# A change to a kernel

A Trainium2 kernel in Tile for eight cores. Each change is traced through the code before it is run; then its result is given, and at the end why.

## The inputs

From the reference program:

~~~python
kernel_name = 'mk_macaron_d1_jaxref_r4_55c593'
_drawn_inputs = setup_float32
def setup_float32(seed: int=0):
    np.random.seed(seed)
    _w = jnp.asarray
    def _L0_attn_setup():
        import jax, jax.numpy as jnp
        import numpy as np
        B, L, D = (4, 512, 512)
        E, N, DT, DC = (1024, 16, 128, 4)
        EPS = 1e-05
        key = jax.random.key(0)
        ks = jax.random.split(key, 12)
        s = lambda k, shape, scale: jax.random.normal(k, shape, jnp.float32) * scale
        return {'x': jax.random.normal(ks[0], (B, L, D), jnp.float32), 'norm_w': jnp.ones((D,), jnp.float32), 'W_skip': s(ks[1], (E, D), 0.02), 'W_in': s(ks[2], (E, D), 0.02), 'conv_w': s(ks[3], (E, 1, DC), 0.1), 'conv_b': jnp.zeros((E,), jnp.float32), 'Wd1': s(ks[4], (DT, E), 0.02), 'Wd2': s(ks[5], (E, DT), 0.02), 'bd2': jnp.zeros((E,), jnp.float32), 'WB': s(ks[6], (N, E), 0.02), 'WC': s(ks[7], (N, E), 0.02), 'A_log': s(ks[8], (E, N), 0.5), 'W_D': jnp.ones((E,), jnp.float32), 'W_out': s(ks[9], (D, E), 0.02)}
    _L0_attn_in = _L0_attn_setup()
    def _L0_ffn_setup():
        import jax, jax.numpy as jnp
        import numpy as np
        def _sparsify_2to4(h):
            B, S, I = h.shape
            g = h.reshape(B, S, I // 4, 4)
            a = jnp.abs(g)
            _, idx = jax.lax.top_k(a, 2)
            pos = jnp.arange(4)
            mask = (pos == idx[..., 0:1]) | (pos == idx[..., 1:2])
            return (g * mask.astype(g.dtype)).reshape(B, S, I)
        key = jax.random.key(0)
        k1, k2, k3, k4 = jax.random.split(key, 4)
        B, S, H, I = (4, 512, 512, 2048)
        x = jax.random.normal(k1, (B, S, H), dtype=jnp.float32)
        w_gate = jax.random.normal(k2, (H, I), dtype=jnp.float32) / np.sqrt(H)
        w_up = jax.random.normal(k3, (H, I), dtype=jnp.float32) / np.sqrt(H)
        w_down = jax.random.normal(k4, (I, H), dtype=jnp.float32) / np.sqrt(I)
        return {'x': x, 'w_gate': w_gate, 'w_up': w_up, 'w_down': w_down}
    _L0_ffn_in = _L0_ffn_setup()
    _d = {'L0_attn_x': _L0_attn_in['x'], 'L0_attn_norm_w': _L0_attn_in['norm_w'], 'L0_attn_W_skip': _L0_attn_in['W_skip'], 'L0_attn_W_in': _L0_attn_in['W_in'], 'L0_attn_conv_w': _L0_attn_in['conv_w'], 'L0_attn_conv_b': _L0_attn_in['conv_b'], 'L0_attn_Wd1': _L0_attn_in['Wd1'], 'L0_attn_Wd2': _L0_attn_in['Wd2'], 'L0_attn_bd2': _L0_attn_in['bd2'], 'L0_attn_WB': _L0_attn_in['WB'], 'L0_attn_WC': _L0_attn_in['WC'], 'L0_attn_A_log': _L0_attn_in['A_log'], 'L0_attn_W_D': _L0_attn_in['W_D'], 'L0_attn_W_out': _L0_attn_in['W_out'], 'L0_ffn_w_gate': _L0_ffn_in['w_gate'], 'L0_ffn_w_up': _L0_ffn_in['w_up'], 'L0_ffn_w_down': _L0_ffn_in['w_down']}
    _x0 = _d['L0_attn_x']
    _d['L0_attn_x'] = jax.random.normal(jax.random.fold_in(jax.random.key(0), 1), (8, 512, 512), dtype=_x0.dtype)
    del _x0
    return _d
def setup_float32(seed=0):
    import zlib
    import numpy as np
    out = dict(_drawn_inputs(seed))
    spreads = {'L0_attn_norm_w': (1.0, 0.2),
     'L0_attn_conv_b': (0.0, 0.1),
     'L0_attn_bd2': (0.0, 0.1),
     'L0_attn_W_D': (1.0, 0.2)}
    factors = {}
    for name, (base, spread) in spreads.items():
        noise = np.random.default_rng([zlib.crc32(name.encode()), seed]).standard_normal(out[name].shape)
        drawn = base * np.exp(spread * noise) if base else spread * noise
        out[name] = jnp.asarray(drawn.astype(out[name].dtype))
    for name, factor in factors.items():
        out[name] = (out[name] * factor).astype(out[name].dtype)
    return out
def setup_inputs():
    return {k: jnp.asarray(v).astype(jnp.bfloat16) for k, v in setup_float32(0).items()}
~~~

## The kernel

This version passes the check below.

~~~python
import contextlib
import concourse.bass as bass
import concourse.tile as tile
from concourse import mybir
A = mybir.AluOpType
F = mybir.ActivationFunctionType
BF = mybir.dt.bfloat16
F32 = mybir.dt.float32
F16 = mybir.dt.float16
U16 = mybir.dt.uint16
ENG = mybir.EngineType
P = 128
L, D, I, E, N, DT = 512, 512, 2048, 1024, 16, 128
H = L // 2
ET = E // P
HS = 16.0
EPS = 1e-5
NG = 4
S = H + 2
RESET = 1e25
def input_shard_spec():
    return {"L0_attn_x": (("core_a", "core_b", "hbm"), None, None)}
def kernel(tc, ins, outs):
    nc = tc.nc
    x = ins["L0_attn_x"]
    out = outs[0]
    with (
        tc.sbuf_pool(name="const", bufs=1, reuse_waits="tile") as cp,
        tc.sbuf_pool(name="wts", bufs=1, reuse_waits="tile") as wp,
        tc.sbuf_pool(name="res", bufs=1, reuse_waits="tile") as rp,
        contextlib.ExitStack() as early,
        tc.psum_pool(name="psb", bufs=1) as pp,
        tc.tile_pool(name="scr", bufs=1, space=bass.MemoryType.DRAM) as dp,
        tc.manual_schedule(engines={ENG.PE, ENG.Activation, ENG.DVE, ENG.Pool, ENG.SP}),
    ):
        ep0 = early.enter_context(tc.sbuf_pool(name="early0", bufs=1, side="right", reuse_waits="tile"))
        x_sb = ep0.tile([P, 4, D], BF, name="x_sb")
        xr = x[0].rearrange("(m p two) d -> two m p d", two=2, p=P)
        for m in range(4):
            (nc.sync if m < 2 else nc.scalar).dma_start(out=x_sb[:, m, :], in_=xr[m // 2, m % 2])
        negA = cp.tile([P, ET, N], F32, name="negA")
        alog = cp.tile([P, ET, N], BF, name="alog")
        with nc.allow_non_contiguous_dma(reason="small parameter"):
            nc.scalar.dma_start(out=alog[:], in_=ins["L0_attn_A_log"].rearrange("(t p) n -> p t n", p=P))
        tiny = cp.tile([P, 4], F32, name="tiny")
        nc.vector.memset(tiny[:], 0.0)
        nc.scalar.activation(negA[:], alog[:], F.Exp)
        nc.scalar.activation(tiny[:, 1:2], tiny[:, 0:1], F.Silu)
        ident = cp.tile([P, P], BF, name="ident")
        nc.gpsimd.memset(ident[:], 0.0)
        nc.gpsimd.affine_select(
            out=ident[:], in_=ident[:], compare_op=A.not_equal, fill=1.0, base=0,
            pattern=[[-1, P]], channel_multiplier=1,
        )
        mhalf = cp.tile([P, 1], F32, name="mhalf")
        nc.gpsimd.memset(mhalf[:], -0.5)
        ones16 = cp.tile([N, P], BF, name="ones16")
        nc.gpsimd.memset(ones16[:], 1.0)
        warm = cp.tile([P, 512], BF, name="warm")
        nc.vector.memset(warm[:], 0.0)
        wg = [wp.tile([P, 4, 512], BF, name=f"wg{g}") for g in range(4)]
        wu = [wp.tile([P, 4, 512], BF, name=f"wu{g}") for g in range(4)]
        wd = ep0.tile([P, 4, 4, D], BF, name="wd")
        wgr = ins["L0_ffn_w_gate"].rearrange("(p k) i -> p k i", k=4)
        wur = ins["L0_ffn_w_up"].rearrange("(p k) i -> p k i", k=4)
        for g in range(4):
            nc.sync.dma_start(out=wg[g][:], in_=wgr[:, :, g * 512 : (g + 1) * 512])
            nc.sync.dma_start(out=wu[g][:], in_=wur[:, :, g * 512 : (g + 1) * 512])
        praw = {}
        def params(name, shape, src):
            raw = cp.tile([P, *shape], BF, name=name + "_r")
            with nc.allow_non_contiguous_dma(reason="small parameter"):
                nc.sync.dma_start(out=raw[:], in_=src)
            t = cp.tile([P, *shape], F32, name=name)
            praw[name] = (t, raw)
            return t
        normw = params("normw", [4], ins["L0_attn_norm_w"].rearrange("(k p) -> p k", p=P))
        convw = params("convw", [ET, 4], ins["L0_attn_conv_w"].rearrange("(t p) o c -> p t (o c)", p=P))
        wD = params("wD", [ET], ins["L0_attn_W_D"].rearrange("(t p) -> p t", p=P))
        convb = params("convb", [ET], ins["L0_attn_conv_b"].rearrange("(t p) -> p t", p=P))
        bd2 = params("bd2", [ET], ins["L0_attn_bd2"].rearrange("(t p) -> p t", p=P))
        wdr = ins["L0_ffn_w_down"].rearrange("(g p k) h -> g p k h", g=4, p=P)
        for g in range(4):
            nc.sync.dma_start(out=wd[:, g, :, :], in_=wdr[g])
        WskT = ep0.tile([P, 4, E], BF, name="WskT")
        xT2 = ep0.tile([P, 4, L], BF, name="xT2")
        ep = early.enter_context(tc.sbuf_pool(name="early", bufs=1, side="right", reuse_waits="tile"))
        WinT = ep.tile([P, 4, E], BF, name="WinT")
        dgc = ep.tile([P, ET, 4, P], BF, name="dgc")
        WoT = wp.tile([P, ET, D], BF, name="WoT")
        Wd1T = ep.tile([P, ET, DT], BF, name="Wd1T")
        Wd2T = ep.tile([P, E], BF, name="Wd2T")
        WBCT = ep.tile([P, ET + 3, 2 * N], BF, name="WBCT")
        dgD = wp.tile([P, ET, P], BF, name="dgD")
        nc.gpsimd.memset(WBCT[:, ET:, :], 0.0)
        for k in range(4):
            nc.sync.dma_start_transpose(out=WinT[:, k, :], in_=ins["L0_attn_W_in"][:, k * P : (k + 1) * P])
        for k in range(4):
            nc.sync.dma_start_transpose(out=WskT[:, k, :], in_=ins["L0_attn_W_skip"][:, k * P : (k + 1) * P])
        for t in range(ET):
            cs = slice(t * P, (t + 1) * P)
            nc.sync.dma_start_transpose(out=WBCT[:, t, 0:N], in_=ins["L0_attn_WB"][:, cs])
            nc.sync.dma_start_transpose(out=WBCT[:, t, N:], in_=ins["L0_attn_WC"][:, cs])
            nc.sync.dma_start_transpose(out=Wd1T[:, t, :], in_=ins["L0_attn_Wd1"][:, cs])
        nc.sync.dma_start_transpose(out=Wd2T[:], in_=ins["L0_attn_Wd2"][:, :])
        for t in range(ET):
            nc.sync.dma_start_transpose(out=WoT[:, t, :], in_=ins["L0_attn_W_out"][:, t * P : (t + 1) * P])
        x1 = rp.tile([P, 4, D], F32, name="x1")
        PT = {}
        for i in range(2):
            PT[6 + i] = pp.tile([P, 512], F32, name=f"B{i}")
        def wides(pool, pre, n):
            for i in range(n):
                PT[f"w{i}"] = pool.tile([P, 4, H], F32, name=f"{pre}w{i}")
        def banks(pool, pre, ids):
            for i in ids:
                PT[i] = pool.tile([P, 512], F32, name=f"{pre}b{i}")
        def wide(i):
            return PT[f"w{i}"][:]
        def bank(i):
            return PT[i][:]
        def ln_stats(src, sp, m, eps):
            mv = sp.tile([P, 2], F32, name="mv", tag="mv", bufs=4)
            r = sp.tile([P, 1], F32, name="r", tag="r", bufs=4)
            ve = sp.tile([P, 1], F32, name="ve", tag="ve", bufs=4)
            st = sp.tile([P, 6], F32, name="st", tag="st", bufs=4)
            nc.vector.bn_stats(st[:], src[:, m, :])
            nc.vector.bn_aggr(mv[:], st[:])
            nc.gpsimd.tensor_scalar(ve[:], mv[:, 1:2], eps, None, A.add)
            nc.gpsimd.tensor_tensor(r[:], ve[:], mhalf[:], op=A.pow)
            return mv, r
        def ln_apply(src, dst, m, mvr):
            mv, r = mvr
            nc.vector.tensor_scalar(dst[:, m, :], src[:, m, :], mv[:, 0:1], r[:], A.subtract, A.mult)
        def pe_transpose(xln, b, m, strided):
            pt = bank(b).bitcast(BF)[:, 0 : 4 * P].rearrange("p (k c) -> p k c", k=4)
            for k in range(4):
                src = xln[:, m, k::4] if strided else xln[:, m, k * P : (k + 1) * P]
                nc.tensor.transpose(pt[:, k, :], src, ident[:])
            return pt
        def evac(pt, xT, m):
            nc.vector.tensor_copy(xT[:, :, m * P : (m + 1) * P], pt)
        rot = [0]
        def gu_mm(xT, g, c0, w, o=0):
            pts = []
            for w_ in (wg, wu):
                i = rot[0] % 3
                rot[0] += 1
                pt = wide(i)[:, :, o : o + w]
                for kk in range(4):
                    for k in range(4):
                        nc.tensor.matmul(
                            pt[:, kk, :], w_[g][:, k, kk::4],
                            xT[:, k, c0 : c0 + w], start=k == 0, stop=k == 3, skip_group_check=True,
                        )
                pts.append(pt)
            return pts
        def gu_post(fp, pts, hs, g, c0, w, fast):
            pg, pu = pts
            def tl(name, n, dt):
                return fp.tile([P, n, H], dt, name=name, tag=name, bufs=2)[:, :, 0:w]
            s = tl("s", 4, BF)
            nc.scalar.activation(s, pg, F.Silu)
            uv = tl("uv", 4, F16)
            nc.scalar.activation(uv, pu, F.Copy, scale=1.0 / HS)
            h = tl("h", 4, F16)
            nc.vector.tensor_tensor(h, uv, s, op=A.mult)
            key = tl("key", 4, U16)
            for kk in range(4):
                nc.vector.tensor_scalar(
                    key[:, kk, :], h[:, kk, :].bitcast(U16), 0x7FFC, 3 - kk, A.bitwise_and, A.bitwise_or
                )
            mx = tl("mx", 2, U16)
            mn = tl("mn", 2, U16)
            nc.vector.tensor_tensor(mx, key[:, 0:2, :], key[:, 2:4, :], op=A.max)
            nc.vector.tensor_tensor(mn, key[:, 0:2, :], key[:, 2:4, :], op=A.min)
            ta = tl("ta", 1, U16)
            tb = tl("tb", 1, U16)
            nc.vector.tensor_tensor(ta, mx[:, 0:1, :], mx[:, 1:2, :], op=A.min)
            nc.vector.tensor_tensor(tb, mn[:, 0:1, :], mn[:, 1:2, :], op=A.max)
            nc.vector.tensor_tensor(ta, ta, tb, op=A.max)
            mask = tl("mask", 4, F16)
            nc.vector.tensor_tensor(mask, key, ta.to_broadcast([P, 4, w]), op=A.is_ge)
            (nc.vector if fast else nc.gpsimd).tensor_tensor(hs[g][:, :, c0 : c0 + w], h, mask, op=A.mult)
        def gu(fp, xT, hs, g, c0, w, fast=False):
            gu_post(fp, gu_mm(xT, g, c0, w), hs, g, c0, w, fast)
        def down_mm(wd, hs, m, b, gs):
            po = bank(b)
            for g in gs:
                for kk in range(4):
                    nc.tensor.matmul(
                        po, hs[g][:, kk, m * P : (m + 1) * P], wd[:, g, kk, :],
                        start=g == 0 and kk == 0, stop=g == 3 and kk == 3, skip_group_check=True,
                    )
            return po
        ALL = range(4)
        f1ps = contextlib.ExitStack()
        with tc.sbuf_pool(name="f1", bufs=1, reuse_waits="tile") as fp:
            p6 = f1ps.enter_context(tc.psum_pool(name="psf1", bufs=1, reuse_waits="tile"))
            wides(p6, "f", 3)
            for i in range(14):
                nc.tensor.matmul(bank(6), warm[:, 0:P], warm[:], start=True, stop=True)
            xln = fp.tile([P, 4, D], BF, name="xln")
            xT = fp.tile([P, 4, L], BF, name="xT")
            hs = [fp.tile([P, 4, L], F16, name=f"hs{g}") for g in range(4)]
            def ln_half(hf):
                ms = (2 * hf, 2 * hf + 1)
                mvs = [ln_stats(x_sb, fp, m, EPS) for m in ms]
                for m, mvr in zip(ms, mvs):
                    ln_apply(x_sb, xln, m, mvr)
            def tr_half(hf):
                for m in (2 * hf, 2 * hf + 1):
                    evac(pe_transpose(xln, 6 + (m + 1) % 2, m, True), xT, m)
            ln_half(0)
            tr_half(0)
            pts0 = gu_mm(xT, 0, 0, H)
            ln_half(1)
            tr_half(1)
            nc.vector.tensor_scalar(negA[:], negA[:], -1.0, -1e-22, A.mult, A.min)
            def mk_dgc(t):
                nc.gpsimd.tensor_tensor(
                    dgc[:, t], ident[:].unsqueeze(1).to_broadcast([P, 4, P]),
                    praw["convw"][1][:, t, :].unsqueeze(2).to_broadcast([P, 4, P]), op=A.mult,
                )
            for g in ALL:
                pts = gu_mm(xT, g, 0, H) if g else pts0
                if g == 2:
                    for t, raw in praw.values():
                        nc.gpsimd.tensor_copy(t[:], raw[:])
                    nc.gpsimd.tensor_scalar(normw[:], normw[:], (1.0 + EPS) ** -0.5, None, A.mult)
                if g >= 2:
                    for t in range(2 * (g - 2), 2 * (g - 1)):
                        mk_dgc(t)
                gu_post(fp, pts, hs, g, 0, H, False)
            for g in ALL:
                pts = gu_mm(xT, g, H, H)
                if g < 3:
                    for t in range(4 + g, 5 + g if g < 2 else 8):
                        mk_dgc(t)
                for W in (WinT, WskT):
                    nc.vector.tensor_scalar(W[:, g, :], W[:, g, :], normw[:, g : g + 1], None, A.mult)
                gu_post(fp, pts, hs, g, H, H, g == 3)
            xln2 = fp.tile([P, 4, D], BF, name="xln2")
            E2 = EPS * EPS / (1.0 + EPS)
            def evac_x1(m, po):
                nc.vector.scalar_tensor_tensor(x1[:, m, :], po, 0.5 * HS, x_sb[:, m, :], A.mult, A.add)
            po = [None] * 4
            po[0] = down_mm(wd, hs, 0, 6, ALL)
            evac_x1(0, po[0])
            mv0 = ln_stats(x1, fp, 0, E2)
            po[1] = down_mm(wd, hs, 1, 7, ALL)
            ln_apply(x1, xln2, 0, mv0)
            evac_x1(1, po[1])
            mv1 = ln_stats(x1, fp, 1, E2)
            f1ps.close()
            p6 = f1ps.enter_context(tc.psum_pool(name="psm1", bufs=1, reuse_waits="tile"))
            banks(p6, "m", range(6))
            def proj(t, cs):
                for k in range(4):
                    nc.tensor.matmul(
                        bank(2 + t % 4)[:, cs], WinT[:, k, t * P : (t + 1) * P], xT2[:, k, cs],
                        start=k == 0, stop=k == 3, skip_group_check=True,
                    )
            po[2] = down_mm(wd, hs, 2, 0, ALL)
            ln_apply(x1, xln2, 1, mv1)
            evac(pe_transpose(xln2, 6, 0, False), xT2, 0)
            evac_x1(2, po[2])
            mv2 = ln_stats(x1, fp, 2, E2)
            evac(pe_transpose(xln2, 7, 1, False), xT2, 1)
            ln_apply(x1, xln2, 2, mv2)
            down_mm(wd, hs, 3, 1, range(3))
            evac(pe_transpose(xln2, 6, 2, False), xT2, 2)
            po[3] = down_mm(wd, hs, 3, 1, [3])
            evac_x1(3, po[3])
            mv3 = ln_stats(x1, fp, 3, E2)
            ln_apply(x1, xln2, 3, mv3)
            for t in range(4):
                proj(t, slice(0, 3 * P))
            evac(pe_transpose(xln2, 7, 3, False), xT2, 3)
            for t in range(4):
                proj(t, slice(3 * P, L))
            nc.gpsimd.tensor_tensor(
                dgD[:], ident[:].unsqueeze(1).to_broadcast([P, ET, P]),
                praw["wD"][1][:].unsqueeze(2).to_broadcast([P, ET, P]), op=A.mult,
            )
        with tc.sbuf_pool(name="mam", bufs=1, reuse_waits="tile") as mp:
            u = mp.tile([P, ET, L], BF, name="u")
            gt = mp.tile([P, ET, L], BF, name="gt")
            dgB = mp.tile([P, 2, N, P], BF, name="dgB")
            dgC = mp.tile([P, 2, 2, N, P], BF, name="dgC")
            Bbc = mp.tile([P, N, H], BF, name="Bbc")
            Cbc = mp.tile([P, NG, 2, H], BF, name="Cbc")
            cbb = mp.tile([P, H], BF, name="cbb")
            dl = mp.tile([P, ET, 3, S], BF, name="dl")
            du = mp.tile([P, ET, L], BF, name="du")
            bt = mp.tile([P, 6, 2 * N, 2], BF, name="bt")
            nc.gpsimd.memset(dl[:, :, 0, H:], 0.0)
            nc.gpsimd.memset(dl[:, :, 2, 1:2], RESET)
            dut, vt = {}, {}
            C2 = mp.tile([N, H], BF, name="C2")
            cbs = mp.tile([N, H], BF, name="cbs")
            def diags(dst, src, n):
                nc.vector.tensor_tensor(
                    dst.rearrange("p n (c w) -> p n c w", w=2),
                    ident[:].rearrange("p (c w) -> p c w", w=2).unsqueeze(1).to_broadcast([P, n, P // 2, 2]),
                    src.unsqueeze(2).to_broadcast([P, n, P // 2, 2]), op=A.mult,
                )
            def mk_dgB(n0, n):
                for lb in range(2):
                    diags(dgB[:, lb, n0 : n0 + n, :], bt[:, 2 + lb, n0 : n0 + n, :], n)
            def mk_dgC(a_, lb):
                diags(dgC[:, a_, lb], bt[:, (2 if a_ else 4) + lb, N:, :], N)
            def s_tr(t):
                dut[t] = mp.tile([P, 2, P], BF, name="duT", tag="duT", bufs=3)
                nc.sync.dma_start_transpose(out=dut[t][:], in_=du[:, t, H:])
            def s_v(t):
                vt[t] = mp.tile([P, H], BF, name="v", tag="v", bufs=2)
                nc.gpsimd.tensor_tensor(vt[t][:], du[:, t, 0:H], cbb[:], op=A.mult)
            with tc.sbuf_pool(name="m1", bufs=1, reuse_waits="tile") as sp:
                p1 = bank(0)
                pBCw = bank(1)
                pBC = pBCw[0 : 2 * N, :]
                ups = {}
                def conv(t):
                    up = ups[t]
                    last = t == ET - 1
                    pc = bank(6 + t % 2).rearrange("p (a k) -> p a k", a=2)
                    taps = [(0, 2, 1, 1), (0, 0, 1, 0), (1, 2, 0, 2), (1, 0, 0, 1)]
                    if last:
                        for c in (3, 1):
                            nc.tensor.matmul(
                                pc, dgc[:, t, c, :], up[:, :, (c + 1) // 2 : (c + 1) // 2 + H],
                                start=c == 3, stop=False, skip_group_check=True,
                            )
                    for i, (oh, c, ih, off) in enumerate(taps):
                        nc.tensor.matmul(
                            pc[:, oh, :], dgc[:, t, c, :], up[:, ih, off : off + H],
                            start=i == 0 and not last, stop=i == len(taps) - 1, skip_group_check=True,
                        )
                    src = pc
                    if not last:
                        src = sp.tile([P, 2, H], F32, name="cu", tag="cu", bufs=2)[:]
                        nc.vector.scalar_tensor_tensor(src, up[:, :, 2:], convw[:, t, 3:4], pc, A.mult, A.add)
                        nc.vector.scalar_tensor_tensor(src, up[:, :, 1 : 1 + H], convw[:, t, 1:2], src, A.mult, A.add)
                    nc.scalar.activation(
                        u[:, t, :].rearrange("p (a k) -> p a k", a=2), src, F.Silu, bias=convb[:, t : t + 1]
                    )
                def acc(t):
                    st, sp_ = t == 0, t == ET - 1
                    nc.tensor.matmul(p1, Wd1T[:, t, :], u[:, t, :], start=st, stop=sp_, skip_group_check=True)
                    nc.tensor.matmul(pBCw, WBCT[:, t : t + 4, :].rearrange("p t n -> p (t n)"), u[:, t, :], start=st, stop=sp_, skip_group_check=True)
                for t in range(ET + 3):
                    if t < ET:
                        b = 2 + t % 4
                        if t >= 4:
                            proj(t, slice(0, L))
                        up = sp.tile([P, 2, H + 2], BF, name="up", tag="up", bufs=4)
                        ups[t] = up
                        nc.gpsimd.memset(up[:, :, 0:2], 0.0)
                        nc.scalar.copy(up[:, :, 2:], bank(b).rearrange("p (a k) -> p a k", a=2))
                    if 0 <= t - 1 < ET:
                        conv(t - 1)
                    if 0 <= t - 3 < ET:
                        acc(t - 3)
                BC = sp.tile([2 * N, L], BF, name="BC")
                d1 = sp.tile([P, L], BF, name="d1")
                nc.scalar.activation(tiny[:, 2:3], tiny[:, 0:1], F.Softplus)
                nc.vector.tensor_copy(d1[:], p1)
                nc.vector.tensor_copy(BC[:], pBC)
                scr = dp.tile([2 * N, L], BF, name="scr")
                nc.sync.dma_start(out=scr[:], in_=BC[:])
                nc.sync.dma_start(out=C2[:], in_=scr[N:, 0:H])
                for n0 in range(0, N, NG):
                    nc.sync.dma_start(
                        out=Bbc[:, n0 : n0 + NG, :],
                        in_=scr[n0 : n0 + NG, 0:H].unsqueeze(0).to_broadcast([P, NG, H]),
                    )
                for a_, c0 in ((1, H), (0, 1)):
                    nc.sync.dma_start(
                        out=Cbc[:, :, a_, :],
                        in_=scr[2 * N - NG :, c0 : c0 + H].unsqueeze(0).to_broadcast([P, NG, H]),
                    )
                def sbank(t):
                    return 2 + t % 4 if t < 6 else t
                def skip_mm(i):
                    t, k = i // 4, i % 4
                    nc.tensor.matmul(
                        bank(sbank(t)), WskT[:, k, t * P : (t + 1) * P], xT2[:, k, :],
                        start=k == 0, stop=k == 3, skip_group_check=True,
                    )
                    if k == 3 and t < 6:
                        nc.vector.tensor_copy(gt[:, t, :], bank(sbank(t)))
                def dview(t):
                    flat = dl[:, t].rearrange("p a s -> p (a s)")
                    return flat[:, 0 : 2 * (S + 1)].rearrange("p (a s) -> p a s", s=S + 1)[:, :, 0:H]
                def delta(t):
                    pd = bank(6 + t % 2)
                    nc.tensor.matmul(pd, Wd2T[:, t * P : (t + 1) * P], d1[:], start=True, stop=True, skip_group_check=True)
                    nc.scalar.activation(
                        dview(t), pd.rearrange("p (a k) -> p a k", a=2), F.Softplus, bias=bd2[:, t : t + 1]
                    )
                def dsum(t):
                    nc.gpsimd.tensor_tensor(dl[:, t, 2, 2 : H + 1], dl[:, t, 0, 1:H], dl[:, t, 1, 2 : H + 1], op=A.add)
                def dmul(t):
                    (nc.gpsimd if t else nc.vector).tensor_tensor(
                        du[:, t, :].rearrange("p (a k) -> p a k", a=2), dview(t),
                        u[:, t, :].rearrange("p (a k) -> p a k", a=2), op=A.mult,
                    )
                def skips(n):
                    pos[0] = min(4 * ET, pos[0] + n)
                    for i in range(pos[0] - n, pos[0]):
                        skip_mm(i)
                pos = [0]
                skips(3)
                for t in range(ET):
                    delta(t)
                    if t == 0:
                        ptb = bank(1).bitcast(BF)[:, 0 : 12 * N].rearrange("p (a n) -> p a n", a=6)
                        for lb in range(6):
                            c0 = lb * P if lb < 4 else 1 + (lb - 4) * P
                            nc.tensor.transpose(ptb[:, lb, :], BC[:, c0 : c0 + P], ident[0 : 2 * N, 0 : 2 * N])
                        nc.vector.tensor_copy(bt[:], ptb.unsqueeze(3).to_broadcast([P, 6, 2 * N, 2]))
                        dsum(0)
                        dmul(0)
                        s_tr(0)
                    skips(1)
                    if t == 1:
                        mk_dgB(0, 4)
                    if t == 4:
                        nc.vector.tensor_tensor(cbs[:], BC[0:N, 0:H], C2[:], op=A.mult)
                    if 1 <= t < 5:
                        dmul(t)
                skips(6)
                nc.tensor.matmul(bank(1)[:, 0:H], ones16[:], cbs[:], start=True, stop=True, skip_group_check=True)
                nc.vector.tensor_copy(cbb[:], bank(1)[:, 0:H])
                mk_dgB(4, 12)
                skips(4)
                skips(4 * ET - pos[0])
            f1ps.close()
            early.close()
            with (
                tc.sbuf_pool(name="m3z", bufs=1, side="right", reuse_waits="tile") as zp,
                tc.sbuf_pool(name="m3", bufs=1, side="right", reuse_waits="tile") as sp,
            ):
                pyps = contextlib.ExitStack()
                pyp = pyps.enter_context(tc.psum_pool(name="pspy", bufs=1, reuse_waits="tile"))
                banks(pyp, "y", range(2))
                pbps = contextlib.ExitStack()
                wides(pbps.enter_context(tc.psum_pool(name="pspb", bufs=1, reuse_waits="tile")), "p", 2)
                GPT = N // NG
                G = ET * GPT
                at, bet, qt, pbt_, hwt, hTt, pyt, tht = ({} for _ in range(8))
                def s_exp(g):
                    t, n0 = g // GPT, (g % GPT) * NG
                    a = at[g] = sp.tile([P, 3, NG, H], F16, name="a", tag="a", bufs=4)
                    for j in range(NG):
                        nc.scalar.activation(a[:, :, j, :], dl[:, t, :, 1 : H + 1], F.Exp, scale=negA[:, t, n0 + j : n0 + j + 1])
                def s_be(g):
                    t, ng = g // GPT, g % GPT
                    b = bet[g] = sp.tile([P, NG, H], BF, name="be", tag="be", bufs=4)
                    nc.gpsimd.tensor_tensor(
                        b[:], Bbc[:, ng * NG : (ng + 1) * NG, :],
                        du[:, t, 0:H].unsqueeze(1).to_broadcast([P, NG, H]), op=A.mult,
                    )
                def s_py(t):
                    py = pyt[t] = bank(t % 2)
                    nc.tensor.matmul(py, dgD[:, t, :], u[:, t, :], start=True, stop=False, skip_group_check=True)
                    nc.tensor.matmul(py[:, 0:H], ident[:], vt[t][:], start=False, stop=False, skip_group_check=True)
                def s_q(g):
                    t, n0 = g // GPT, (g % GPT) * NG
                    q = qt[g] = sp.tile([P, NG, H], BF, name="q", tag="q", bufs=2)
                    nc.vector.tensor_tensor(q[:], at[g][:, 1], bet[g][:], op=A.mult)
                def s_pb(g):
                    t, n0 = g // GPT, (g % GPT) * NG
                    q = qt[g]
                    pb = pbt_[g] = wide(g % 2)
                    for j in range(0, NG, 2):
                        for lb in range(2):
                            nc.tensor.matmul(
                                pb[:, j : j + 2, lb * P : (lb + 1) * P], dut[t][:, lb, :],
                                dgB[:, lb, n0 + j : n0 + j + 2, :], start=lb == 0, stop=False, skip_group_check=True,
                            )
                    for j in range(0, NG, 2):
                        nc.tensor.matmul(pb[:, j : j + 2, :], ident[:], q[:, j : j + 2, :], start=False, stop=True, skip_group_check=True)
                def s_scan(g):
                    t, n0 = g // GPT, (g % GPT) * NG
                    a = at[g]
                    hw = hwt[g] = zp.tile([P, 2, NG, H], BF, name="hw", tag="hw", bufs=4)
                    nc.vector.tensor_tensor_scan(
                        hw[:, 1].rearrange("p n k -> p (n k)"), a[:, 2].rearrange("p n k -> p (n k)"),
                        pbt_[g].rearrange("p n k -> p (n k)"), 0.0, A.mult, A.add,
                    )
                    if g <= QS - 1:
                        s_q(g + 1)
                    if g >= QS - 1 and ok(g + 2):
                        s_q(g + 2)
                    if not w_pool(g):
                        s_w(g, nc.vector)
                def w_pool(g):
                    return 4 <= g < G - 3 and g % 2 == 0
                def s_w(g, eng):
                    hT = hTt[g] = zp.tile([P, 2, NG, 2, P], BF, name="hT", tag="hT", bufs=5)
                    halves = g >= G - 3
                    for a_ in (1, 0):
                        if a_ == 0:
                            eng.tensor_tensor(hwt[g][:, 0], at[g][:, 0], hwt[g][:, 1], op=A.mult)
                        if halves and g < GZ:
                            nc.sync.dma_start_transpose(
                                out=hT[:, a_].rearrange("p n b e -> p (n b) e"),
                                in_=hwt[g][:, a_].rearrange("p n k -> p (n k)"),
                            )
                    if halves and g < GZ:
                        return
                    if g < GZ:
                        nc.sync.dma_start_transpose(
                            out=hT[:].rearrange("p a n b e -> p (a n b) e"), in_=hwt[g][:].rearrange("p a n k -> p (a n k)")
                        )
                    else:
                        for a_ in (1, 0):
                            nc.vector.tensor_tensor(
                                hT[:, a_].rearrange("p n b e -> p n (b e)"), hwt[g][:, a_], Cbc[:, :, a_, :], op=A.mult
                            )
                def s_acc(g):
                    t, n0 = g // GPT, (g % GPT) * NG
                    py, hT = pyt[t], hTt[g]
                    for a_ in (1, 0):
                        for j in range(NG):
                            last = n0 + j == N - 1 and a_ == 0
                            if g >= GZ:
                                z = hT[:, a_, j].rearrange("p b e -> p (b e)")
                                c0, w = (H, H) if a_ else (1, H - 1)
                                nc.tensor.matmul(
                                    py[:, c0 : c0 + w], ident[:], z[:, 0:w], start=False, stop=last, skip_group_check=True
                                )
                                continue
                            for lb in range(2):
                                c0 = H + lb * P if a_ else 1 + lb * P
                                w = P - 1 if not a_ and lb else P
                                nc.tensor.matmul(
                                    py[:, c0 : c0 + w], hT[:, a_, j, lb, :], dgC[:, a_, lb, n0 + j, 0:w],
                                    start=False, stop=last and lb == 1, skip_group_check=True,
                                )
                def s_tanh(t):
                    th = tht[t] = sp.tile([P, L], BF, name="th", tag="th", bufs=2)
                    nc.scalar.activation(th[:], gt[:, t, :], F.Tanh, scale=0.5)
                def s_out(t):
                    for hf in range(2) if t == ET - 1 else range(1):
                        cs = slice(hf * H, (hf + 1) * H) if t == ET - 1 else slice(0, L)
                        th = tht[t][:, cs]
                        nc.vector.scalar_tensor_tensor(th, th, 1.0, pyt[t][:, cs], A.add, A.mult)
                        nc.vector.tensor_tensor(gt[:, t, cs], th, gt[:, t, cs], op=A.mult)
                OB = (6, 7, 4, 5)
                def outproj(m, ts):
                    for t in ts:
                        nc.tensor.matmul(
                            bank(OB[m]), gt[:, t, m * P : (m + 1) * P], WoT[:, t, :],
                            start=t == 0, stop=t == ET - 1, skip_group_check=True,
                        )
                def ok(g):
                    return 0 <= g < G
                LAG = 4
                QS = 6
                GZ = G - 1
                accd = [0]
                def accs(upto):
                    while accd[0] <= upto:
                        g = accd[0]
                        s_acc(g)
                        if g % GPT == GPT - 1:
                            outs_due.append(g // GPT)
                        accd[0] += 1
                outs_due = []
                for i in range(-3, G):
                    if ok(i + 3):
                        s_exp(i + 3)
                    if i == -3:
                        s_be(0)
                        s_be(1)
                        s_v(0)
                        dsum(1)
                        s_be(2)
                        for t in (6, 7):
                            nc.scalar.copy(gt[:, t, :], bank(t))
                    elif i == -1:
                        s_q(0)
                        s_pb(0)
                        s_tr(1)
                    elif i >= 0 and ok(i + 3):
                        s_be(i + 3)
                    if i >= QS and ok(i + 1):
                        s_pb(i + 1)
                    if ok(i - 1) and w_pool(i - 1):
                        s_w(i - 1, nc.gpsimd)
                    if ok(i):
                        s_scan(i)
                        if i == 0:
                            mk_dgC(1, 0)
                        if i < 6:
                            dsum(i + 2)
                        if i in (6, 9, 12):
                            dmul(3 + i // 3)
                        if 1 <= i < 4:
                            mk_dgC(*((0, 0), (1, 1), (0, 1))[i - 1])
                        if i < QS:
                            s_pb(i + 1)
                        if i % GPT == GPT - 2:
                            s_tanh(i // GPT)
                    if i > 0 and ok(i + 4) and (i + 4) % GPT == 0:
                        s_tr((i + 4) // GPT)
                    if ok(i + 2) and i + 2 > 0 and (i + 2) % GPT == 0:
                        s_v((i + 2) // GPT)
                    due, outs_due[:] = list(outs_due), []
                    for t in due:
                        s_out(t)
                    accs(i - LAG + max(0, min(2, i - G + 3)))
                    if i >= 0 and i % GPT == 1:
                        s_py(i // GPT)
                    if G - 3 <= i <= G - 2:
                        outproj(i - G + 3, range(ET - 2))
                for t in outs_due:
                    s_out(t)
                outs_due[:] = []
                accs(G - 1)
                s_out(ET - 1)
                pbps.close()
                banks(pyps.enter_context(tc.psum_pool(name="pspo", bufs=1, reuse_waits="tile")), "o", range(2, 6))
                outproj(0, [ET - 2])
                outproj(1, [ET - 2])
                outproj(2, range(2))
                outproj(0, [ET - 1])
                outproj(1, [ET - 1])
                outproj(2, range(2, ET))
                outproj(3, range(ET))
        with (
            tc.sbuf_pool(name="gath", bufs=1, reuse_waits="tile") as gp,
            tc.sbuf_pool(name="f2", bufs=1, reuse_waits="tile") as fp,
        ):
            mine = gp.tile([P, 4, D], BF, name="mine")
            pieces = [(0, 0, D), (1, 0, D), (2, 0, D), (3, 0, D // 2), (3, D // 2, D)]
            every = [gp.tile([P, 8, c1 - c0], BF, name=f"every{j}") for j, (m, c0, c1) in enumerate(pieces)]
            wd2 = fp.tile([P, 4, 4, D], BF, name="wd2")
            for g in range(4):
                nc.sync.dma_start(out=wd2[:, g, :, :], in_=wdr[g])
            xln = fp.tile([P, 4, D], BF, name="xlnb")
            xT = fp.tile([P, 4, L], BF, name="xTb")
            hs = [fp.tile([P, 4, L], F16, name=f"hsb{g}") for g in range(4)]
            mvs = {}
            def x1_add(m):
                nc.vector.scalar_tensor_tensor(x1[:, m, :], bank(OB[m]), 0.5, x1[:, m, :], A.mult, A.add)
            x1_add(0)
            mvs[0] = ln_stats(x1, fp, 0, EPS)
            x1_add(1)
            mvs[1] = ln_stats(x1, fp, 1, EPS)
            ln_apply(x1, xln, 0, mvs[0])
            evac(pe_transpose(xln, 6, 0, True), xT, 0)
            ln_apply(x1, xln, 1, mvs[1])
            x1_add(2)
            x1_add(3)
            pyps.close()
            f2ps = contextlib.ExitStack()
            wides(f2ps.enter_context(tc.psum_pool(name="psf2", bufs=1, reuse_waits="tile")), "g", 3)
            rot[0] = 0
            with tc.collective(replica_groups=[list(range(8))], shared_outs=[e[:] for e in every], sems=5) as cc:
                orr = out.rearrange("r (m p two) d -> two m p r d", two=2, p=P)
                def finish(m, po):
                    for j, (m_, c0, c1) in enumerate(pieces):
                        if m_ != m:
                            continue
                        nc.vector.scalar_tensor_tensor(
                            mine[:, m, c0:c1], po[:, c0:c1], 0.5 * HS, x1[:, m, c0:c1], A.mult, A.add
                        )
                        inc = cc.remote_dma_broadcast_einops(
                            every[j][:], mine[:, m, c0:c1], remote_sem=cc.sems[j], repeat="R p f -> S p R f"
                        )
                        cc.wait_inc(cc.sems[j], inc, acquire=[every[j][:]])
                        nc.sync.dma_start(out=orr[m // 2, m % 2][:, :, c0:c1], in_=every[j][:])
                def gate_up(g, w_, i, c0, w, o):
                    pt = wide(i)[:, :, o : o + w]
                    for kk in range(4):
                        for k in range(4):
                            nc.tensor.matmul(
                                pt[:, kk, :], w_[g][:, k, kk::4], xT[:, k, c0 : c0 + w],
                                start=k == 0, stop=k == 3, skip_group_check=True,
                            )
                gate_up(0, wg, 0, 0, P, 0)
                nc.scalar.copy(xT[:, :, P : 2 * P], pe_transpose(xln, 7, 1, True))
                gate_up(0, wu, 1, 0, P, 0)
                gate_up(0, wg, 0, P, P, P)
                gate_up(0, wu, 1, P, P, P)
                pts0 = [wide(0), wide(1)]
                for m in range(2, 4):
                    mvs[m] = ln_stats(x1, fp, m, EPS)
                for m in range(2, 4):
                    ln_apply(x1, xln, m, mvs[m])
                gate_up(1, wg, 2, 0, H, 0)
                evac(pe_transpose(xln, 6, 2, True), xT, 2)
                evac(pe_transpose(xln, 7, 3, True), xT, 3)
                gu_post(fp, pts0, hs, 0, 0, H, False)
                gate_up(1, wu, 0, 0, H, 0)
                pts1 = [wide(2), wide(0)]
                rot[0] = 1
                for g in range(1, 4):
                    gu_post(fp, pts1 if g == 1 else gu_mm(xT, g, 0, H), hs, g, 0, H, False)
                for g in ALL:
                    gu(fp, xT, hs, g, H, P, fast=True)
                    if g >= 2:
                        finish(g - 2, down_mm(wd2, hs, g - 2, 6 + g % 2, ALL))
                for g in ALL:
                    pts = gu_mm(xT, g, H + P, P)
                    if g == 2:
                        finish(2, po)
                    gu_post(fp, pts, hs, g, H + P, P, True)
                    if g == 1:
                        po = down_mm(wd2, hs, 2, 6, ALL)
                down_mm(wd2, hs, 3, 7, range(3))
                finish(3, down_mm(wd2, hs, 3, 7, [3]))
            f2ps.close()
~~~

## The check

Each version is built for the chip and then run in the instruction-level simulator with its race detector on. The run must end, and the outputs must be finite and agree with the reference within bounds. A version can fail by a data race, a semaphore race, a deadlock, NaN or inf, wrong values, a read of memory that it has not written, or a refusal by the build. The simulator fills memory that was never written with NaN and refuses most reads of bytes that still belong to an earlier tile. Tile gives a tile its slot at its first write; tiles of one tag take their slots in the order in which the code first writes them, while other ready work may be reordered; a deadlock over slots is found when the kernel is built. The race detector takes semaphore waits and drains, with what follows from them, as order. Queue order serves between TensorE's matmuls and transposes, except in the row-tile case below; on another engine it does not order a compute instruction's write after an earlier compute instruction's read, whatever the distance. It also counts as data races, when nothing orders them, two engines on one PSUM bank and 32-partition quadrant, reads included; two matmuls from different row tiles of one tiling mode into one bank and quadrant; and two Pool instructions in which different Q7 cores both read or both write the same 16 partitions, the cores being counted from each operand's start partition. A wait on an engine's compute instruction covers its earlier compute instructions. Most reads of SBUF or PSUM bytes last written under another tensor's name are refused, padding included.

## Change 1, to the kernel above

~~~diff
--- before.py
+++ after.py
@@ -288,7 +288,8 @@
             gt = mp.tile([P, ET, L], BF, name="gt")
             dgB = mp.tile([P, 2, N, P], BF, name="dgB")
             dgC = mp.tile([P, 2, 2, N, P], BF, name="dgC")
-            Bbc = mp.tile([P, N, H], BF, name="Bbc")
+            dgE = mp.tile([P, 2, N - NG, P], BF, name="dgE")
+            Bbc = mp.tile([P, NG, H], BF, name="Bbc")
             Cbc = mp.tile([P, NG, 2, H], BF, name="Cbc")
             cbb = mp.tile([P, H], BF, name="cbb")
             dl = mp.tile([P, ET, 3, S], BF, name="dl")
@@ -308,6 +309,8 @@
             def mk_dgB(n0, n):
                 for lb in range(2):
                     diags(dgB[:, lb, n0 : n0 + n, :], bt[:, 2 + lb, n0 : n0 + n, :], n)
+            def mk_dgE(lb):
+                diags(dgE[:, lb], bt[:, lb, NG:N, :], N - NG)
             def mk_dgC(a_, lb):
                 diags(dgC[:, a_, lb], bt[:, (2 if a_ else 4) + lb, N:, :], N)
             def s_tr(t):
@@ -370,11 +373,9 @@
                 scr = dp.tile([2 * N, L], BF, name="scr")
                 nc.sync.dma_start(out=scr[:], in_=BC[:])
                 nc.sync.dma_start(out=C2[:], in_=scr[N:, 0:H])
-                for n0 in range(0, N, NG):
-                    nc.sync.dma_start(
-                        out=Bbc[:, n0 : n0 + NG, :],
-                        in_=scr[n0 : n0 + NG, 0:H].unsqueeze(0).to_broadcast([P, NG, H]),
-                    )
+                def ld_B(dst, n0):
+                    nc.sync.dma_start(out=dst, in_=scr[n0 : n0 + NG, 0:H].unsqueeze(0).to_broadcast([P, NG, H]))
+                ld_B(Bbc[:], 0)
                 for a_, c0 in ((1, H), (0, 1)):
                     nc.sync.dma_start(
                         out=Cbc[:, :, a_, :],
@@ -453,13 +454,24 @@
                 def s_exp(g):
                     t, n0 = g // GPT, (g % GPT) * NG
                     a = at[g] = sp.tile([P, 3, NG, H], F16, name="a", tag="a", bufs=4)
+                    rows = 2 if prod(g) else 3
                     for j in range(NG):
-                        nc.scalar.activation(a[:, :, j, :], dl[:, t, :, 1 : H + 1], F.Exp, scale=negA[:, t, n0 + j : n0 + j + 1])
+                        nc.scalar.activation(
+                            a[:, 0:rows, j, :], dl[:, t, 0:rows, 1 : H + 1], F.Exp, scale=negA[:, t, n0 + j : n0 + j + 1]
+                        )
+                def prod(g):
+                    return g >= GPT and g % GPT == 2
+                def rpath(g):
+                    return g >= GPT and g % GPT != 0
+                def s_prod(g):
+                    a = at[g]
+                    nc.gpsimd.memset(a[:, 2, :, 0:1], 0.0)
+                    nc.vector.tensor_tensor(a[:, 2, :, 1:H], a[:, 0, :, 0 : H - 1], a[:, 1, :, 1:H], op=A.mult)
                 def s_be(g):
                     t, ng = g // GPT, g % GPT
-                    b = bet[g] = sp.tile([P, NG, H], BF, name="be", tag="be", bufs=4)
+                    b = bet[g] = sp.tile([P, NG, H], BF, name="be", tag="be", bufs=3)
                     nc.gpsimd.tensor_tensor(
-                        b[:], Bbc[:, ng * NG : (ng + 1) * NG, :],
+                        b[:], (bb[ng] if g < GPT and ng else Bbc)[:],
                         du[:, t, 0:H].unsqueeze(1).to_broadcast([P, NG, H]), op=A.mult,
                     )
                 def s_py(t):
@@ -469,7 +481,18 @@
                 def s_q(g):
                     t, n0 = g // GPT, (g % GPT) * NG
                     q = qt[g] = sp.tile([P, NG, H], BF, name="q", tag="q", bufs=2)
-                    nc.vector.tensor_tensor(q[:], at[g][:, 1], bet[g][:], op=A.mult)
+                    if rpath(g):
+                        nc.vector.tensor_tensor(
+                            q[:], at[g][:, 1], du[:, t, 0:H].unsqueeze(1).to_broadcast([P, NG, H]), op=A.mult
+                        )
+                        rT = qt[g] = sp.tile([P, NG, 2, P], BF, name="rT", tag="rT", bufs=3)
+                        nc.sync.dma_start_transpose(
+                            out=rT[:].rearrange("p n b e -> p (n b) e"), in_=q[:].rearrange("p n k -> p (n k)")
+                        )
+                    else:
+                        nc.vector.tensor_tensor(q[:], at[g][:, 1], bet[g][:], op=A.mult)
+                    if prod(g):
+                        s_prod(g)
                 def s_pb(g):
                     t, n0 = g // GPT, (g % GPT) * NG
                     q = qt[g]
@@ -480,6 +503,14 @@
                                 pb[:, j : j + 2, lb * P : (lb + 1) * P], dut[t][:, lb, :],
                                 dgB[:, lb, n0 + j : n0 + j + 2, :], start=lb == 0, stop=False, skip_group_check=True,
                             )
+                    if rpath(g):
+                        for j in range(NG):
+                            for lb in range(2):
+                                nc.tensor.matmul(
+                                    pb[:, j, lb * P : (lb + 1) * P], q[:, j, lb, :], dgE[:, lb, n0 + j - NG, :],
+                                    start=False, stop=True, skip_group_check=True,
+                                )
+                        return
                     for j in range(0, NG, 2):
                         nc.tensor.matmul(pb[:, j : j + 2, :], ident[:], q[:, j : j + 2, :], start=False, stop=True, skip_group_check=True)
                 def s_scan(g):
@@ -490,14 +521,17 @@
                         hw[:, 1].rearrange("p n k -> p (n k)"), a[:, 2].rearrange("p n k -> p (n k)"),
                         pbt_[g].rearrange("p n k -> p (n k)"), 0.0, A.mult, A.add,
                     )
+                    if not w_pool(g) and g == 0:
+                        s_w(g, nc.vector)
+                        mk_dgC(1, 0)
                     if g <= QS - 1:
                         s_q(g + 1)
                     if g >= QS - 1 and ok(g + 2):
                         s_q(g + 2)
-                    if not w_pool(g):
+                    if not w_pool(g) and g:
                         s_w(g, nc.vector)
                 def w_pool(g):
-                    return 4 <= g < G - 3 and g % 2 == 0
+                    return 2 <= g < G - 3
                 def s_w(g, eng):
                     hT = hTt[g] = zp.tile([P, 2, NG, 2, P], BF, name="hT", tag="hT", bufs=5)
                     halves = g >= G - 3
@@ -559,7 +593,7 @@
                 def ok(g):
                     return 0 <= g < G
                 LAG = 4
-                QS = 6
+                QS = 3
                 GZ = G - 1
                 accd = [0]
                 def accs(upto):
@@ -574,6 +608,10 @@
                     if ok(i + 3):
                         s_exp(i + 3)
                     if i == -3:
+                        bb = {}
+                        for ng in range(1, GPT):
+                            bb[ng] = sp.tile([P, NG, H], BF, name="bb", tag="rT", bufs=3)
+                            ld_B(bb[ng][:], ng * NG)
                         s_be(0)
                         s_be(1)
                         s_v(0)
@@ -585,7 +623,7 @@
                         s_q(0)
                         s_pb(0)
                         s_tr(1)
-                    elif i >= 0 and ok(i + 3):
+                    elif i >= 0 and ok(i + 3) and not rpath(i + 3):
                         s_be(i + 3)
                     if i >= QS and ok(i + 1):
                         s_pb(i + 1)
@@ -593,8 +631,8 @@
                         s_w(i - 1, nc.gpsimd)
                     if ok(i):
                         s_scan(i)
-                        if i == 0:
-                            mk_dgC(1, 0)
+                        if 1 <= i < 3:
+                            mk_dgE(i - 1)
                         if i < 6:
                             dsum(i + 2)
                         if i in (6, 9, 12):
~~~

### Trace

1. Hunks in order.
- H1: adds `dgE` [P,2,12,128] bf16 (6144 B) and cuts `Bbc` to [P,4,256] (8192 B to 2048 B); pool `mam` is unchanged in total.
- H2: `mk_dgE(lb)` builds diagonals from `bt[:, lb, 4:16]`.
- H3: `ld_B`; `Bbc` holds only rows 0..3 of B.
- H4: `s_exp` writes 2 rows for `prod` groups; `s_prod` forms row 2; `be` bufs 4 to 3; `s_be` reads `bb[ng]` for g=1..3.
- H5: `s_q` on `rpath` multiplies by `du` and DMA-transposes into tag `rT` (bufs 3).
- H6: `s_pb` on `rpath` uses matmuls `rT` x `dgE`.
- H7: `s_w(0)` and `mk_dgC(1,0)` move before `s_q(1)`; `w_pool` covers g=2..28.
- H8: QS 6 to 3.
- H9: three `bb` tiles in tag `rT`.
- H10: `s_be` skipped on `rpath`.
- H11: `mk_dgE` at i=1,2.

2. Predicates. GPT=4, G=32. `rpath`: g=5,6,7,9,10,11,...,31. `prod`: g=6,10,...,30, all inside `rpath`.

3. Call order with QS=3.
- `s_q`: q0 at i=-1; scan0 gives q1; scan1 gives q2; scan2 gives q3 and q4; scan i>=3 gives q(i+2), ending with q31 at i=29. Each group once.
- `s_pb`: pb0 at i=-1; pb1, pb2, pb3 after scans 0, 1, 2; pb(i+1) at the top of i>=3, so pb4 at i=3 and pb31 at i=30. Every `s_pb(g)` follows `s_q(g)` and precedes `s_scan(g)`.
- `s_be`: 0, 1, 2 at i=-3, 3 at i=0, 4 at i=1, then 8 at i=5, 12 at i=9, up to 28. `s_q(4)` at i=2 finds `bet[4]`.
- `bb` is a name of `kernel`, bound at i=-3 before `s_be(1)`; `ld_B` and `scr` outlive the `m1` pool.

4. Is each new operand written before it is read? `dgE` half 0 at i=1, half 1 at i=2; the first reader is `s_pb(5)` at i=4. `s_q(g)` reads `du[:, t]`: q5 at i=3 needs t=1 (written in `m1`, as are t=2..4); `dmul(5)` i=6, `dmul(6)` i=9, `dmul(7)` i=12, against q21 at i=19, q25 at i=23. `a[g]` is written at i=g-3, read by `s_q` at i=g-2. `bb` reads `scr` rows 4..15, written by `dma_start(out=scr[:], in_=BC[:])`. All covered.

5. Slots of tag `be` (3). be3, written at i=0 on Pool, needs be0 released; its reader `s_q(0)` is at i=-1. be4 at i=1 needs be1, read by q1 at i=0. be8 needs be2, read at i=1. Each releasing reader comes earlier in program order.

6. Slots of tag `q` (2). At i=2, q3 needs q1 (read by pb1, i=0) and q4 needs q2 (read by pb2, issued at i=1 after scan1). At i=3, q5 needs q3, read by pb3 at i=2. q6 needs q4, read by pb4 at i=3. From q5 onward the reader is the transpose issued right after. No cycle.

7. Slots of tag `rT` (3). Sizes: `bb` 4x256x2 = 2048 B, `rT` 4x2x128x2 = 2048 B. bb1..bb3 fill the slots. rT5 (i=3) needs bb1, read by `s_be(1)`; rT6 needs bb2; rT7 (i=5) needs bb3, read by `s_be(3)` at i=0. rT9 (i=7) needs rT5, read by pb5 at i=4. The transpose writes all 2048 B, so no byte of `bb` is read under the new name.

8. Slots of tag `a` (4). With `w_pool(g)` for 2..28, `a[g]` is last read by the Pool `s_w(g)` at i=g+1, placed, up to g=27, after `s_exp(g+4)` in the program, which needs that slot. Is there a cycle? `s_exp(g+4)` on ScalarE waits for Pool `s_w(g)`, which waits for scan(g) at i=g. Pool work ahead of it in iteration g+1 is only `s_be(g+4)`, needing `du` and a `be` slot, not `a[g+4]`. The new Pool `memset(a[:, 2, :, 0:1])` for group g+2 is issued at i=g and needs the slot of a[g+2], held before by a[g-2], whose Pool reader ran at i=g-1. `s_exp(g+2)` waits only on that same read. ScalarE's `s_tanh` depends on `th` slots freed by `s_out`, earlier in DVE order. The chain runs backward in i only.

9. `hw` (4) and `hT` (5). hw(g) at i=g needs hw(g-4), transposed by i=g-3. hT(g) at i=g+1 (at i=g for g=29..31) needs hT(g-5), consumed by `accs` at i=g-1. `s_acc(g)` at i=g+4 follows `s_w(g)`. g=29 uses DVE inside `s_scan`, and `w_pool(29)` is false, so no double call. g=0 takes the first branch only, g=1 the last.

10. Values of `s_prod`. Row 2 of `dl` at column 1+k: column 1 is RESET, column c>=2 is `dl[0,c-1] + dl[1,c]`. `dview` places even deltas at row 0 columns 0..255 and odd deltas at flat 259.., which is row 1 columns 1..256. So a0[k]=exp(A·dl0[k+1]), a1[k]=exp(A·dl1[k+1]), a2[k]=exp(A·(dl0[k]+dl1[k+1])) = a0[k-1]·a1[k] for k>=1. The new line is `a[:,0,:,0:H-1] * a[:,1,:,1:H]`, the same product. a2[0]=exp(negA·1e25) is 0, matching the memset. Three fp16 roundings replace one; underflow goes to 0. The 2-byte offset is element aligned, which the Trainium skill's page "SBUF — State Buffer" gives as the start rule. Memset and product write disjoint columns, and both precede scan(g).

11. Values of the r path. Before: pb[e,n,k] += a1[e,n,k]·B[n,k]·du[e,k], with k in the first half. Now q=a1·du. The transpose into `(n b) e` has the same layout as `hT`: rT[p,n,b,e]=q[e,n,b·128+p]. The matmul gives out[e,c]=Σp rT[p,j,lb,e]·dgE[p,lb,·,c] = q[e,j,lb·128+c]·B[n,lb·128+c]. `bt[:, lb]` for lb=0,1 is the transpose of `BC` columns `lb*P`, the first half. Index `n0 + j - NG`: n0=4 gives 0..3 (n=4..7), n0=12 gives 8..11 (n=12..15), inside 12. `diags` shapes: dst [P,12,64,2], src [P,12,2] broadcast.

12. PSUM flags. `wide` is 4x256 fp32, two banks; j pairs 0-1 and 2-3 have one bank each. The Trainium skill's page "PSUM — Partial Sum Buffer" states that a start clears the bits of the whole bank, and later matmuls overwrite where clear and add where set. lb=0 starts and sets its columns, lb=1 overwrites its own, so all 512 columns are set when the eight new `start=False` matmuls add. No other start hits that bank in between. Several `stop=True` in a bank: `last_mm` has no effect, and `skip_group_check=True` is passed.

13. Transposes. rT, hT and duT all issue from `nc.sync`, one stream, bf16, SBUF destination, 128 partitions. On the SP queue rT(i+2) waits on DVE q(i+2); hT(i-1) ahead of it waits on Pool `s_w(i-1)`, which needs only scan(i-1). The `bb` loads at i=-3 land in right-side space freed by `early.close()`, covered by `reuse_waits="tile"`; their former users are earlier in the program.

14. Space. `m3`: a 24576, be 6144, q 4096, rT 6144, th 2048 = 43008, up 4096. `m3z`: 16384+20480 = 36864. Right side 79872. `mam`: 8192+8192+8192+16384+6144+2048+4096+512+12384+8192+768+512+512+1536+1024 = 78688. `wts` 32768+8192+2048 = 43008, `res` 8192, `const` about 3000. Total about 212760 against about 212992 usable: in bytes, `const` is negA 512, alog 256, tiny 32, ident 256, mhalf 32, ones16 256, warm 1024, raws 32+64+32+32+32, floats 32+128+32+32+32 = 2816 at 32-byte padding. Sum 79872+78688+43008+8192+2816 = 212576, which is 416 B under 212992. The cut of `be` to 3 and the sharing of `rT` are what keep it inside.

15. Weighing. No slot cycle, unwritten read or index error came up. The narrowest point is SBUF space, 416 B of margin on an approximate limit, which would show as a build refusal. The riskiest new access is the `start=False` accumulation of `q[:, j, lb, :]` against `dgE`, closed by `start=lb == 0` in the preceding `dgB` matmuls and by `mk_dgE(i - 1)` at i=1,2. Extra fp16 rounding in `s_prod` is a smaller risk. The forecast is a pass.

Verdict before the run: it passes the check (chance of passing: 70 in 100).

### Result

The version passed the check.

## Why change 1 passed

A near version deadlocked:

~~~text
concourse.bass_interp.DeadlockException: Deadlock detected!
Tile a_1306 (needed by I-1307, InstMemset from kernel.py::459) is waiting for a slot of tag 'a' (without tag= or offset=, a tile's tag is its name) of pool 'm3' (bufs=4); all of that tag's slots are held by a_1220, a_1235, a_1257, a_1282.
If the tiles on a line above must be live at the same time, raise bufs= for their tag or give some of them another tag.
Core 0, ins I-1309, InstActivation from kernel.py::461 deadlocked waiting for instruction I-1308, InstActivation from kernel.py::461 to start in instruction I-1309
[cut]
~~~

From that version to this one:

~~~diff
--- before.py
+++ after.py
@@ -456,6 +456,4 @@
                     a = at[g] = sp.tile([P, 3, NG, H], F16, name="a", tag="a", bufs=4)
                     rows = 2 if prod(g) else 3
-                    if prod(g):
-                        nc.gpsimd.memset(a[:, 2, :, 0:1], 0.0)
                     for j in range(NG):
                         nc.scalar.activation(
@@ -468,4 +466,5 @@
                 def s_prod(g):
                     a = at[g]
+                    nc.gpsimd.memset(a[:, 2, :, 0:1], 0.0)
                     nc.vector.tensor_tensor(a[:, 2, :, 1:H], a[:, 0, :, 0 : H - 1], a[:, 1, :, 1:H], op=A.mult)
                 def s_be(g):
~~~

The weakest place is tag `a` (`bufs=4`) once `w_pool` became `2 <= g < G - 3`. For g=2..27 the last reader of `a[g]` is the Pool `s_w(i - 1, nc.gpsimd)` at i=g+1, which the loop issues after `s_exp(i + 3)`, the call that opens `a[g+4]` and needs that slot.

The deciding rule is Tile's: a tile takes its slot at its first write. The code adds `manual_schedule` over Pool.

In the near version the first write of a `prod` tile was `nc.gpsimd.memset(a[:, 2, :, 0:1], 0.0)` inside `s_exp`. For g=6, at i=3, it waits on Pool for the slot of `a[2]`, whose releasing `s_w(2)` stands behind it on the same Pool queue. The message agrees in form: `a_1306`, needed by I-1307, an InstMemset, waits while four tiles hold tag 'a'. It names no groups, but its line 459 is the memset that the diff removes, and g=6 is the first `prod` group, so the code makes it `a[6]` waiting on `a[2]`..`a[5]`.

Here the memset sits in `s_prod`, reached from `s_q(g + 2)` in `s_scan`, one iteration later. The first write of `a[6]` is the ScalarE `activation`, and ScalarE can wait while Pool runs `s_w(2)` at i=3. The memset follows at i=4, behind that read. On the chip: not run.

The trace in hindsight. Step 8 decided it and closed the very cycle the near version hit: the memset for group g+2 comes at i=g, after the Pool reader of a[g-2] at i=g-1.

A count that is right: step 7, "rT9 (i=7) needs rT5". The tag runs bb1, bb2, bb3, rT5, rT6, rT7, rT9 over 3 slots, so that holds on recount; the sums of step 14 also recount (43008, 36864, 78688, 2816, 212576). Steps 6, 4 and 9 each hold a false statement, and none changes the result. Step 6 says that from q5 onward the reader is the transpose, but q8, q12, ..., q28 are not `rpath`: their reader is the `ident` matmul of `s_pb(g)` at i=g-1, which still precedes the write of q(g+2) at i=g. Step 4 puts `s_q(g)` at i=g-2, which fails for g=0..3, where it comes at i=g-1. Step 9 puts `s_acc(g)` at i=g+4, but `s_acc(27)` comes at i=30, `s_acc(28)` and `s_acc(29)` at i=31, and the last two after the loop, each still after its `s_w`.

Step 14 rested on an approximate limit of 212992 (about 208 KiB usable) and guessed 32-byte padding; step 12 assumed that repeated `stop=True` is accepted. The result shows that the tiles fit and that the flags are accepted, without giving the exact limit or padding, and it settles the fp16 rounding of `s_prod` for these inputs.

To carry over. When a change moves the last reader of a tagged tile to another engine or adds a new first write to it, find which instruction first writes the tile and check that the read freeing its slot is not queued behind that write on the same engine.
